# A change to a kernel

A Trainium2 kernel in raw Bass. Each change is traced through the code before it is run; then its result is given, and at the end why.

## The reference

~~~python
import numpy as np
import jax
import jax.numpy as jnp
def _softmax(x, axis=-1):
    return jax.nn.softmax(x, axis=axis)
def _gelu(x):
    return jax.nn.gelu(x, approximate=True)
def _silu(x):
    return jax.nn.silu(x)
def _sigmoid(x):
    return jax.nn.sigmoid(x)
def _layernorm(x, axis=-1, eps=1e-05):
    m = jnp.mean(x, axis=axis, keepdims=True)
    v = jnp.var(x, axis=axis, keepdims=True)
    return (x - m) / jnp.sqrt(v + eps)
def _scatter_add(tgt, idx, src, axis=0):
    return tgt.at[idx].add(src)
def _segment_sum(src, seg, n):
    return jax.ops.segment_sum(src, seg, n)
kernel_name = 'mk_rec_standalone_d1_rec_r8_120f6f'
def setup_inputs(seed: int=0):
    np.random.seed(seed)
    _w = jnp.asarray
    def _rec_inputs():
        import jax
        import jax.numpy as jnp
        _rk = jax.random.key(seed)
        r_x = -0.000611745 + 1.00059 * jax.random.normal(jax.random.fold_in(_rk, 1), (2048, 39, 16), jnp.float32)
        return r_x
    r_x = _rec_inputs()
    def _L0_rec_setup():
        import jax, jax.numpy as jnp
        import numpy as np
        key = jax.random.key(seed)
        k1, k2, k3 = jax.random.split(key, 3)
        B, M, D = (512, 39, 16)
        H = [128, 128]
        x = jax.random.normal(k1, (B, M, D), dtype=jnp.float32)
        W0 = jax.random.normal(k2, (1, M * M, H[0]), dtype=jnp.float32) * 0.05
        W1 = jax.random.normal(k3, (1, M * H[0], H[1]), dtype=jnp.float32) * 0.05
        return {'x': x, 'W0': W0, 'W1': W1}
    _L0_rec_all = _L0_rec_setup()
    _L0_rec_in = {k: v for k, v in _L0_rec_all.items() if k in ('W0', 'W1')}
    del _L0_rec_all
    return {'r_x': r_x, 'L0_rec_W0': _L0_rec_in['W0'], 'L0_rec_W1': _L0_rec_in['W1']}
def reference(r_x, L0_rec_W0, L0_rec_W1):
    import jax
    import jax.numpy as jnp
    def _L0_rec_ref(x, W0, W1):
        import jax, jax.numpy as jnp
        import numpy as np
        m = x.shape[1]
        x0 = x
        xk = x
        outs = []
        for W in (W0, W1):
            Hk = xk.shape[1]
            Hn = W.shape[-1]
            Wr = W.reshape(m, Hk, Hn)
            xk = jnp.einsum('bid,bjd,ijh->bhd', x0, xk, Wr)
            outs.append(xk)
        result = jnp.concatenate(outs, axis=1)
        return jnp.sum(result, axis=-1)
    y = _L0_rec_ref(r_x, L0_rec_W0, L0_rec_W1)
    return y
_drawn_inputs = setup_inputs
def setup_inputs(seed=0):
    import zlib
    import numpy as np
    out = dict(_drawn_inputs(seed))
    spreads = {}
    factors = {}
    for name, (base, spread) in spreads.items():
        noise = np.random.default_rng([zlib.crc32(name.encode()), seed]).standard_normal(out[name].shape)
        drawn = base * np.exp(spread * noise) if base else spread * noise
        out[name] = jnp.asarray(drawn.astype(out[name].dtype))
    for name, factor in factors.items():
        out[name] = (out[name] * factor).astype(out[name].dtype)
    return out
~~~

## The kernel

This version passes the check below.

~~~python
from contextlib import ExitStack
import numpy as np
import concourse.bass as bass
from concourse import mybir
F32 = mybir.dt.float32
F32R = mybir.dt.float32r
ALU = mybir.AluOpType
COPY = mybir.ActivationFunctionType.Copy
SQUARE = mybir.ActivationFunctionType.Square
P = 128
B, M, D = 2048, 39, 16
H = 128
GC = 512
NG = B * D // GC
TILES = 7
FULL = TILES - 1
LEFT = range(18, 30)
LEFT_HI, LEFT_HI2, LEFT_LO = 0, M, 2 * M
NQ = GC // P
BQ = P // D
MI = M + 1
CB = 8
NB = CB * GC // D
NCH = NG // CB
LO_ROW = 64
LO_AT = 2 * M
REP = (0, 2, 4)
LOADED = (1, 3, 5)
WHOLE = (1, 3)
SPLIT = (0, 2, 4, 5)
POOL_PROD = (1, 3)
DVE_PROD = (0, 2, 4, 5)
POOL_LOW = (2, 5)
DVE_LOW = (0, 4, FULL)
HIGHS = (*SPLIT, FULL)
ORDER = (*HIGHS, *WHOLE)
MAINS = [0, 1, 2, 3, None, 4, 5, FULL]
NW = 4
PIECES = -(-M // NW)
STEPS = len(MAINS)
SLOT = {0: 0, 2: 1, "turn": 2, 4: 3}
FILL_AT = {1: ("turn",), 4: (0, 2), 5: (4,)}
RING = 4
G_AT = {4: (0, 1), 5: (2,), 6: (3,)}
XSB = 4
PPG = 2
def pair_slots():
    left = set(LEFT)
    cap = [FULL * len(range(v, P, M)) for v in range(M)]
    own = {(i, i): i for i in range(M) if i not in left}
    for i in range(M):
        for s in range(1, (M + 1) // 2):
            j = (i + s) % M
            own[min(i, j), max(i, j)] = i
    count = [0] * M
    for v in own.values():
        count[v] += 1
    for v in range(M):
        while count[v] < cap[v]:
            back, queue, found = {v: None}, [v], None
            while queue and found is None:
                a = queue.pop(0)
                for u in range(M):
                    if u not in back and own[min(u, a), max(u, a)] == u:
                        back[u] = a
                        queue.append(u)
                        if count[u] > cap[u]:
                            found = u
                            break
            u = found
            while back[u] is not None:
                a = back[u]
                own[min(u, a), max(u, a)] = a
                u = a
            count[found] -= 1
            count[v] += 1
    assert count == cap
    free = {v: [(t, m) for t in range(FULL) for m in range(v, P, M)] for v in range(M)}
    slots = [(*free[v].pop(), v, i + j - v) for (i, j), v in sorted(own.items())]
    for i in LEFT:
        slots += [(FULL, r + i, i, i) for r in (LEFT_HI, LEFT_HI2, LEFT_LO)]
    return slots
def build(nc, xa, xb, xd, w0a, w0b, w1, sel, ident, out):
    with ExitStack() as ctx:
        def sb(name, shape, dt=F32):
            return ctx.enter_context(nc.sbuf_tensor(name, shape, dt))
        def sem(name):
            return ctx.enter_context(nc.semaphore(name))
        w0h = sb("w0h", [P, len(HIGHS), H], F32R)
        w0l = sb("w0l", [P, len(HIGHS), H], F32R)
        w0w = sb("w0w", [P, len(WHOLE), H])
        selr = sb("selr", [P, len(REP), P], F32R)
        w1h = sb("w1h", [P, M, H], F32R)
        w1l = sb("w1l", [P, M, H], F32R)
        gh = sb("gh", [P, MI, NB], F32R)
        gl = sb("gl", [P, MI, NB], F32R)
        xs = sb("xs", [P, XSB, GC])
        xhl = sb("xhl", [P, 2, GC], F32R)
        xr = sb("xr", [P, len(LOADED), GC])
        f = sb("f", [P, RING, GC])
        fh = sb("fh", [P, RING, GC], F32R)
        fl = sb("fl", [P, len(SPLIT), GC], F32R)
        fw = sb("fw", [P, len(WHOLE), GC])
        x1 = sb("x1", [P, 2, GC])
        x1th = sb("x1th", [P, NQ, H], F32R)
        x1tl = sb("x1tl", [P, NQ, H], F32R)
        xdr = sb("xdr", [P, 2, NQ, MI])
        xdhl = sb("xdhl", [P, 2, NQ, 2, MI], F32R)
        xbd = sb("xbd", [P, 2, NQ, 2, BQ, MI], F32R)
        outs = sb("outs", [P, 2, NB])
        idn = sb("idn", [P, P])
        ring = ctx.enter_context(nc.psum_tensor("ring", [P, RING, GC], F32))
        acc = ctx.enter_context(nc.psum_tensor("acc", [P, 2, GC], F32))
        pg = ctx.enter_context(nc.psum_tensor("pg", [P, 2, GC], F32))
        f_flat = f[:, :, :].rearrange("p s c -> p (s c)")
        x1_flat = x1[:, :, :].rearrange("p s c -> p (s c)")
        sel_raw = f_flat[:, 0:len(REP) * P]
        w0a_raw = f_flat[:, 2 * GC:2 * GC + TILES * H]
        w0b_raw = x1_flat[:, 0:TILES * H]
        consts_in = sem("consts_in")
        ident_in = sem("ident_in")
        sel_ready = sem("sel_ready")
        w0_sum = sem("w0_sum")
        w0_high = sem("w0_high")
        w0_ready = sem("w0_ready")
        xbd_zero = sem("xbd_zero")
        w1_in = sem("w1_in")
        w1_high = sem("w1_high")
        w1_ready = sem("w1_ready")
        xs_in = [sem(f"xs_in{n}") for n in range(XSB)]
        x_high = sem("x_high")
        x_low = sem("x_low")
        xr_in = [sem("xr_in0"), sem("xr_in1")]
        xd_in = [sem("xd_in0"), sem("xd_in1")]
        xd_high = sem("xd_high")
        xd_low = sem("xd_low")
        xbd_in = [sem("xbd_in0"), sem("xbd_in1")]
        rep_done = sem("rep_done")
        prod_dve = sem("prod_dve")
        prod_pool = sem("prod_pool")
        high_done = sem("high_done")
        low_dve = sem("low_dve")
        low_pool = sem("low_pool")
        main_done = sem("main_done")
        x1_ready = sem("x1_ready")
        turned = sem("turned")
        x1t_high = sem("x1t_high")
        x1t_low = sem("x1t_low")
        g_done = sem("g_done")
        g_high = sem("g_high")
        g_low = sem("g_low")
        fin_done = sem("fin_done")
        out1_ready = sem("out1_ready")
        out2_ready = sem("out2_ready")
        outs_dma = sem("outs_dma")
        def tile_n(g, t):
            return TILES * g + t + 1
        def nth_of(tiles, g, t):
            return len(tiles) * g + tiles.index(t) + 1
        def nth(j, gi, bufs):
            return CB // bufs * j + gi // bufs + 1
        def wait_product(eng, g, t):
            if t in POOL_PROD:
                eng.wait_ge(prod_pool, nth_of(POOL_PROD, g, t))
            else:
                eng.wait_ge(prod_dve, nth_of(DVE_PROD, g, t))
        def wait_high(eng, g, t):
            eng.wait_ge(high_done, nth_of(HIGHS, g, t))
        def wait_low(eng, g, t):
            if t in POOL_LOW:
                eng.wait_ge(low_pool, nth_of(POOL_LOW, g, t))
            else:
                eng.wait_ge(low_dve, nth_of(DVE_LOW, g, t))
        def buf(gi, t):
            return (len(HIGHS) * gi + HIGHS.index(t)) % RING
        def before(t):
            n = HIGHS.index(t) - RING
            return (0, HIGHS[n]) if n >= 0 else (-1, HIGHS[n + len(HIGHS)])
        def wait_f_free(eng, g, gi, t, first):
            if t in WHOLE:
                if not (first and gi == 0):
                    eng.wait_ge(main_done, tile_n(g - 1, t))
                return
            dg, dt = before(t)
            if not (first and gi == 0 and dg < 0):
                wait_high(eng, g + dg, dt)
                wait_low(eng, g + dg, dt)
        def g_at(gi, q):
            b0 = ((gi - 1) % CB) * (NB // CB) + q * BQ
            return slice(b0, b0 + BQ)
        def g_psum(q):
            return pg[:, q % 2, 0:BQ * MI].rearrange("p (b i) -> p i b", b=BQ)
        block = ctx.enter_context(nc.Block())
        @block.sync
        def _(sp):
            def load_x(j, gi):
                sp.dma_start(xs[:, gi % XSB, :], xa[CB * j + gi]).then_inc(xs_in[gi % XSB], 16)
            def load_right(g, first_slot, slots):
                to = slice(first_slot, first_slot + slots)
                sp.dma_start(xr[:, to, :], xb[g, :, to, :]).then_inc(xr_in[first_slot], 16)
            def load_xd(j, gi):
                sp.dma_start(xdr[:, gi % 2, :, :], xd[CB * j + gi]).then_inc(xd_in[gi % 2], 16)
            def w1_load(p):
                n = min(NW, M - NW * p)
                if p:
                    sp.wait_ge(w1_ready, p)
                sp.dma_start(outs[:, :, :].rearrange("p a b -> p (a b)")[:, 0:n * H],
                             w1[:, NW * p * H:(NW * p + n) * H])\
                  .then_inc(w1_in if p < PIECES - 1 else outs_dma, 16)
            def blocks(g, gi, first):
                sp.wait_ge(xd_low, g + 1)
                if first:
                    sp.wait_ge(xbd_zero, 1)
                s = gi % 2
                for b in range(BQ):
                    rows = slice(D * b, D * b + D)
                    sp.dma_start(xbd[rows, s, :, :, b, :].rearrange("p q s i -> p (q s) i").bitcast(F32),
                                 xdhl[rows, s, :, :, :].rearrange("p q s i -> p (q s) i").bitcast(F32))\
                      .then_inc(xbd_in[s], 16)
            def send(c):
                sp.wait_ge(out1_ready, c + 1)
                sp.wait_ge(out2_ready, c + 1)
                sp.dma_start(out[c], outs[:, :, :]).then_inc(outs_dma, 16)
            def chunk(j, first, last):
                for gi in range(CB):
                    g = CB * j + gi
                    if not (first and gi == 0):
                        sp.wait_ge(main_done, TILES * g)
                    if not (last and gi + XSB - 1 >= CB):
                        load_x(j, gi + XSB - 1)
                    if not (last and gi == CB - 1):
                        wait_product(sp, g, LOADED[1])
                        wait_product(sp, g, LOADED[2])
                        load_right(g + 1, 1, 2)
                    blocks(g, gi, first and gi < 2)
                    if not (last and gi + 2 >= CB):
                        load_xd(j, gi + 2)
                        wait_product(sp, g + 1, LOADED[0])
                        load_right(g + 2, 0, 1)
                    if gi == 2 and not first:
                        send(j - 1)
                    if first:
                        for p in range(PPG * gi + 1, min(PPG * (gi + 1) + 1, PIECES)):
                            w1_load(p)
            load_x(0, 0)
            sp.dma_start(sel_raw, sel).then_inc(consts_in, 16)
            sp.dma_start(w0a_raw, w0a).then_inc(consts_in, 16)
            sp.dma_start(w0b_raw, w0b).then_inc(consts_in, 16)
            load_right(0, 0, 1)
            load_right(0, 1, 2)
            load_xd(0, 0)
            load_xd(0, 1)
            sp.dma_start(idn[:, :], ident).then_inc(ident_in, 16)
            load_x(0, 1)
            load_x(0, 2)
            w1_load(0)
            wait_product(sp, 0, LOADED[0])
            load_right(1, 0, 1)
            chunk(0, True, False)
            with sp.Fori(1, NCH - 1) as j:
                chunk(j, False, False)
            chunk(NCH - 1, False, True)
            send(NCH - 1)
            sp.wait_ge(outs_dma, 16 * (NCH + 1))
        @block.tensor
        def _(pe):
            def fill_rep(g, gi, t, first):
                if not (first and gi == 0):
                    wait_product(pe, g - 1, t)
                if t == 0:
                    pe.wait_ge(x_low, g + 1)
                nc.tensor.matmul(ring[:, SLOT[t], :], selr[:, REP.index(t), :], xhl[:, gi % 2, :],
                                 start=True, stop=True).then_inc(rep_done, 1)
            def fill_turn(g, gi, fresh):
                pe.wait_ge(x1_ready, g + 1)
                if not fresh:
                    pe.wait_ge(x1t_low, g)
                for q in range(NQ):
                    last = nc.tensor.transpose(ring[:, SLOT["turn"], q * H:(q + 1) * H],
                                               x1[:, gi % 2, q * P:(q + 1) * P], idn[:, :])
                last.then_inc(turned, 1)
            def main(g, gi, t, fresh):
                if t == 0 and not fresh:
                    pe.wait_ge(x1_ready, g - 1)
                o = acc[:, gi % 2, :]
                if t in WHOLE:
                    wait_product(pe, g, t)
                    nc.tensor.matmul(o, w0w[:, WHOLE.index(t), :], fw[:, WHOLE.index(t), :], start=False, stop=False)\
                      .then_inc(main_done, 1)
                    return
                wait_high(pe, g, t)
                wait_low(pe, g, t)
                s = buf(gi, t)
                wh, wl = w0h[:, HIGHS.index(t), :], w0l[:, HIGHS.index(t), :]
                if t < FULL:
                    nc.tensor.matmul(o, wh, fh[:, s, :], start=t == 0, stop=False)
                    nc.tensor.matmul(o, wl, fh[:, s, :], start=False, stop=False)
                    nc.tensor.matmul(o, wh, fl[:, SPLIT.index(t), :], start=False, stop=False).then_inc(main_done, 1)
                else:
                    nc.tensor.matmul(o, wl, fh[:, s, :], start=False, stop=True).then_inc(main_done, 1)
            def g_tile(j, g, gi, q, fresh, after_final):
                s = gi % 2
                if q == 0:
                    pe.wait_ge(x1t_low, g + 1)
                    pe.wait_ge(xbd_in[s], 16 * BQ * nth(j, gi, 2))
                    if after_final is not None:
                        pe.wait_ge(out2_ready, after_final)
                if not (fresh and q < 2):
                    pe.wait_ge(g_low, NQ * g + q - 1)
                o = pg[:, q % 2, 0:BQ * MI]
                xh = xbd[:, s, q, 0, :, :].rearrange("p b i -> p (b i)")
                xl = xbd[:, s, q, 1, :, :].rearrange("p b i -> p (b i)")
                nc.tensor.matmul(o, x1th[:, q, :], xh, start=True, stop=False)
                nc.tensor.matmul(o, x1th[:, q, :], xl, start=False, stop=False)
                nc.tensor.matmul(o, x1tl[:, q, :], xh, start=False, stop=True).then_inc(g_done, 1)
            def final(c):
                pe.wait_ge(g_low, CB * NQ * (c + 1))
                pe.wait_ge(w1_ready, PIECES)
                o = pg[:, 0, 0:NB]
                for i in range(M):
                    nc.tensor.matmul(o, w1h[:, i, :], gh[:, i, :], start=i == 0, stop=False)
                    nc.tensor.matmul(o, w1l[:, i, :], gh[:, i, :], start=False, stop=False)
                    last = nc.tensor.matmul(o, w1h[:, i, :], gl[:, i, :], start=False, stop=i == M - 1)
                last.then_inc(fin_done, 1)
            def chunk(j, first, last):
                for gi in range(CB):
                    g = CB * j + gi
                    for k in range(STEPS):
                        if k in FILL_AT:
                            for what in FILL_AT[k]:
                                if what == "turn":
                                    if not (first and gi == 0):
                                        fill_turn(g - 1, gi - 1, first and gi == 1)
                                elif not (last and gi == CB - 1):
                                    fill_rep(g + 1, gi + 1, what, first)
                        if MAINS[k] is not None:
                            main(g, gi, MAINS[k], first and gi < 2)
                        if not (first and gi == 0):
                            for q in G_AT.get(k, ()):
                                g_tile(j, g - 1, gi - 1, q, first and gi == 1,
                                       j if gi == 1 and not first else None)
                        if k == 0 and gi == 1 and not first:
                            final(j - 1)
            pe.wait_ge(sel_ready, 1)
            fill_rep(0, 0, 0, True)
            fill_rep(0, 0, 2, True)
            fill_rep(0, 0, 4, True)
            pe.wait_ge(w0_ready, 3)
            pe.wait_ge(ident_in, 16)
            chunk(0, True, False)
            with pe.Fori(1, NCH - 1) as j:
                chunk(j, False, False)
            chunk(NCH - 1, False, True)
            fill_turn(NG - 1, CB - 1, False)
            for q in range(NQ):
                g_tile(NCH - 1, NG - 1, CB - 1, q, False, None)
            final(NCH - 1)
        @block.scalar
        def _(act):
            def high(g, gi, t, first):
                s = buf(gi, t)
                dg, dt = before(t)
                if not (first and gi == 0 and dg < 0):
                    act.wait_ge(main_done, tile_n(g + dg, dt))
                if t < FULL:
                    wait_product(act, g, t)
                    nc.scalar.activation(fh[:, s, :], f[:, s, :], COPY).then_inc(high_done, 1)
                else:
                    wait_f_free(act, g, gi, t, first)
                    nc.scalar.activation(f[96:P, s, :], xs[96:P, gi % XSB, :], SQUARE)
                    nc.scalar.activation(fh[:, s, :], xs[:, gi % XSB, :], SQUARE).then_inc(high_done, 1)
            def x1_out(g, gi):
                act.wait_ge(main_done, tile_n(g, FULL))
                nc.scalar.activation(x1[:, gi % 2, :], acc[:, gi % 2, :], COPY).then_inc(x1_ready, 1)
            def x_split(j, gi, first):
                g = CB * j + gi
                act.wait_ge(xs_in[gi % XSB], 16 * nth(j, gi, XSB))
                if not first:
                    act.wait_ge(rep_done, len(REP) * (g - 1))
                nc.scalar.activation(xhl[:, gi % 2, :], xs[:, gi % XSB, :], COPY).then_inc(x_high, 1)
            def xd_split(j, gi, first):
                g = CB * j + gi
                act.wait_ge(xd_in[gi % 2], 16 * nth(j, gi, 2))
                if not first:
                    act.wait_ge(xbd_in[gi % 2], 16 * BQ * (nth(j, gi, 2) - 1))
                nc.scalar.activation(xdhl[:, gi % 2, :, 0, :], xdr[:, gi % 2, :, :], COPY).then_inc(xd_high, 1)
            def turned_high(g, gi):
                act.wait_ge(turned, g + 1)
                nc.scalar.activation(x1th[:, :, :],
                                     ring[:, SLOT["turn"], :].rearrange("p (q h) -> p q h", h=H), COPY)\
                  .then_inc(x1t_high, 1)
            def g_high_part(g, gi, q, freed):
                act.wait_ge(g_done, NQ * g + q + 1)
                if q == 0 and freed is not None:
                    act.wait_ge(fin_done, freed)
                    act.wait_ge(out1_ready, freed)
                nc.scalar.activation(gh[:, :, g_at(gi + 1, q)], g_psum(q), COPY).then_inc(g_high, 1)
            def final_out(c):
                act.wait_ge(fin_done, c + 1)
                act.wait_ge(outs_dma, 16 * (c + 1))
                nc.scalar.activation(outs[:, 1, :], pg[:, 0, 0:NB], COPY).then_inc(out2_ready, 1)
            def w1_piece(p):
                n = min(NW, M - NW * p)
                if p < PIECES - 1:
                    act.wait_ge(w1_in, 16 * (p + 1))
                else:
                    act.wait_ge(outs_dma, 16)
                nc.scalar.activation(w1h[:, NW * p:NW * p + n, :],
                                     outs[:, :, :].rearrange("p a b -> p (a b)")[:, 0:n * H], COPY)\
                  .then_inc(w1_high, 1)
            def chunk(j, first, last):
                for gi in range(CB):
                    g = CB * j + gi
                    prev = not (first and gi == 0)
                    more = not (last and gi == CB - 1)
                    piece = PPG * gi if first else PIECES
                    if prev and not (first and gi == 1):
                        g_high_part(g - 2, gi - 2, 3, None)
                    if prev:
                        x1_out(g - 1, gi - 1)
                    if more:
                        x_split(j, gi + 1, first and gi == 0)
                    if prev:
                        turned_high(g - 1, gi - 1)
                    high(g, gi, 4, first)
                    high(g, gi, 5, first)
                    high(g, gi, FULL, first)
                    if more:
                        xd_split(j, gi + 1, first and gi == 0)
                    if gi == 1 and not first:
                        final_out(j - 1)
                    if piece < PIECES:
                        w1_piece(piece)
                    if prev:
                        g_high_part(g - 1, gi - 1, 0, j if gi == 1 and not first else None)
                    if more:
                        high(g + 1, gi + 1, 0, False)
                    if prev:
                        g_high_part(g - 1, gi - 1, 1, None)
                    if more:
                        high(g + 1, gi + 1, 2, False)
                    if prev:
                        g_high_part(g - 1, gi - 1, 2, None)
                    if piece + 1 < PIECES:
                        w1_piece(piece + 1)
            x_split(0, 0, True)
            xd_split(0, 0, True)
            act.wait_ge(consts_in, 48)
            nc.scalar.activation(selr[:, :, :], sel_raw.rearrange("p (t m) -> p t m", m=P), COPY)\
              .then_inc(sel_ready, 1)
            act.wait_ge(w0_sum, 1)
            n = len(HIGHS)
            nc.scalar.activation(w0h[:, :, :], w0a_raw[:, 0:n * H].rearrange("p (t h) -> p t h", h=H), COPY)\
              .then_inc(w0_high, 1)
            nc.scalar.activation(w0l[:, n - 1, :], w0b_raw[:, (n - 1) * H:n * H], COPY).then_inc(w0_high, 1)
            high(0, 0, 0, True)
            high(0, 0, 2, True)
            chunk(0, True, False)
            with act.Fori(1, NCH - 1) as j:
                chunk(j, False, False)
            chunk(NCH - 1, False, True)
            g_high_part(NG - 2, CB - 2, 3, None)
            x1_out(NG - 1, CB - 1)
            turned_high(NG - 1, CB - 1)
            for q in range(NQ):
                g_high_part(NG - 1, CB - 1, q, None)
            final_out(NCH - 1)
        @block.vector
        def _(dve):
            def product(j, gi, t, first):
                g = CB * j + gi
                if t in REP:
                    dve.wait_ge(rep_done, nth_of(REP, g, t))
                    right = ring[:, SLOT[t], :]
                else:
                    dve.wait_ge(xr_in[min(LOADED.index(t), 1)], 16 * (g + 1))
                    right = xr[:, LOADED.index(t), :]
                wait_f_free(dve, g, gi, t, first)
                nc.vector.tensor_tensor(f[:, buf(gi, t), :], right, xs[:, gi % XSB, :], ALU.mult)\
                  .then_inc(prod_dve, 1)
            def low(g, gi, t):
                s = buf(gi, t)
                wait_high(dve, g, t)
                if t < FULL:
                    nc.vector.tensor_tensor(fl[:, SPLIT.index(t), :], f[:, s, :], fh[:, s, :], ALU.subtract)\
                      .then_inc(low_dve, 1)
                else:
                    nc.vector.tensor_tensor(fh[96:P, s, :], f[96:P, s, :], fh[96:P, s, :], ALU.subtract)\
                      .then_inc(low_dve, 1)
            def turned_low(g, gi):
                dve.wait_ge(x1t_high, g + 1)
                nc.vector.tensor_tensor(x1tl[:, :, :],
                                        ring[:, SLOT["turn"], :].rearrange("p (q h) -> p q h", h=H),
                                        x1th[:, :, :], ALU.subtract).then_inc(x1t_low, 1)
            def g_low_part(g, gi, q):
                dve.wait_ge(g_high, NQ * g + q + 1)
                nc.vector.tensor_tensor(gl[:, :, g_at(gi + 1, q)], g_psum(q), gh[:, :, g_at(gi + 1, q)],
                                        ALU.subtract).then_inc(g_low, 1)
            def chunk(j, first, last):
                for gi in range(CB):
                    g = CB * j + gi
                    prev = not (first and gi == 0)
                    more = not (last and gi == CB - 1)
                    if prev and not (first and gi == 1):
                        g_low_part(g - 2, gi - 2, 3)
                    product(j, gi, 4, first)
                    product(j, gi, 5, first)
                    if prev:
                        turned_low(g - 1, gi - 1)
                    low(g, gi, 4)
                    if more:
                        product(j, gi + 1, 0, False)
                        product(j, gi + 1, 2, False)
                    low(g, gi, FULL)
                    if prev:
                        g_low_part(g - 1, gi - 1, 0)
                        g_low_part(g - 1, gi - 1, 1)
                    if more:
                        low(g + 1, gi + 1, 0)
                    if prev:
                        g_low_part(g - 1, gi - 1, 2)
            dve.wait_ge(consts_in, 48)
            n = len(SPLIT)
            nc.vector.tensor_tensor(w0a_raw[:, 0:n * H], w0a_raw[:, 0:n * H], w0b_raw[:, 0:n * H],
                                    ALU.add).then_inc(w0_sum, 1)
            nc.vector.tensor_tensor(w0w[:, :, :],
                                    w0a_raw[:, (n + 1) * H:TILES * H].rearrange("p (t h) -> p t h", h=H),
                                    w0b_raw[:, (n + 1) * H:TILES * H].rearrange("p (t h) -> p t h", h=H),
                                    ALU.add).then_inc(w0_ready, 1)
            dve.wait_ge(w0_high, 2)
            nc.vector.tensor_tensor(w0l[:, 0:n, :], w0a_raw[:, 0:n * H].rearrange("p (t h) -> p t h", h=H),
                                    w0h[:, 0:n, :], ALU.subtract).then_inc(w0_ready, 1)
            last = w0b_raw[:, n * H:(n + 1) * H]
            nc.vector.tensor_tensor(last, last, w0l[:, n, :], ALU.subtract).then_inc(w0_sum, 1)
            dve.wait_ge(w0_sum, 2)
            nc.vector.tensor_tensor(w0l[:, n, :], last, w0h[:, n, :], ALU.add).then_inc(w0_ready, 1)
            dve.wait_ge(w0_ready, 3)
            dve.wait_ge(sel_ready, 1)
            product(0, 0, 0, True)
            product(0, 0, 2, True)
            low(0, 0, 0)
            chunk(0, True, False)
            with dve.Fori(1, NCH - 1) as j:
                chunk(j, False, False)
            chunk(NCH - 1, False, True)
            g_low_part(NG - 2, CB - 2, 3)
            turned_low(NG - 1, CB - 1)
            for q in range(NQ):
                g_low_part(NG - 1, CB - 1, q)
        @block.gpsimd
        def _(pool):
            def product(j, gi, t, first):
                g = CB * j + gi
                pool.wait_ge(xr_in[min(LOADED.index(t), 1)], 16 * (g + 1))
                pool.wait_ge(xs_in[gi % XSB], 16 * nth(j, gi, XSB))
                wait_f_free(pool, g, gi, t, first)
                nc.gpsimd.tensor_tensor(fw[:, WHOLE.index(t), :], xr[:, LOADED.index(t), :], xs[:, gi % XSB, :],
                                        ALU.mult).then_inc(prod_pool, 1)
            def low(g, gi, t):
                s = buf(gi, t)
                wait_high(pool, g, t)
                nc.gpsimd.tensor_tensor(fl[:, SPLIT.index(t), :], f[:, s, :], fh[:, s, :], ALU.subtract)\
                  .then_inc(low_pool, 1)
            def x_split(g, gi):
                pool.wait_ge(x_high, g + 1)
                nc.gpsimd.tensor_tensor(xhl[LO_ROW:P, gi % 2, :], xs[LO_ROW:P, gi % XSB, :],
                                        xhl[LO_ROW:P, gi % 2, :], ALU.subtract).then_inc(x_low, 1)
            def xd_split(g, gi):
                pool.wait_ge(xd_high, g + 1)
                nc.gpsimd.tensor_tensor(xdhl[:, gi % 2, :, 1, :], xdr[:, gi % 2, :, :], xdhl[:, gi % 2, :, 0, :],
                                        ALU.subtract).then_inc(xd_low, 1)
            def w1_piece(p):
                n = min(NW, M - NW * p)
                pool.wait_ge(w1_high, p + 1)
                nc.gpsimd.tensor_tensor(w1l[:, NW * p:NW * p + n, :],
                                        outs[:, :, :].rearrange("p a b -> p (a b)")[:, 0:n * H]
                                        .rearrange("p (n h) -> p n h", h=H),
                                        w1h[:, NW * p:NW * p + n, :], ALU.subtract).then_inc(w1_ready, 1)
            def first_out(c):
                pool.wait_ge(g_low, CB * NQ * (c + 1))
                pool.wait_ge(outs_dma, 16 * (c + 1))
                nc.gpsimd.tensor_tensor(outs[:, 0, :], gh[:, M, :], gl[:, M, :], ALU.add)\
                  .then_inc(out1_ready, 1)
            def chunk(j, first, last):
                for gi in range(CB):
                    g = CB * j + gi
                    more = not (last and gi == CB - 1)
                    piece = PPG * gi if first else PIECES
                    product(j, gi, 3, first)
                    if more:
                        wait_product(pool, g, 3)
                        x_split(g + 1, gi + 1)
                        pool.wait_ge(x_low, g + 2)
                    low(g, gi, 5)
                    if piece < PIECES:
                        w1_piece(piece)
                    if more:
                        product(j, gi + 1, 1, False)
                        xd_split(g + 1, gi + 1)
                    if gi == 1 and not first:
                        first_out(j - 1)
                    if more:
                        low(g + 1, gi + 1, 2)
                    if piece + 1 < PIECES:
                        w1_piece(piece + 1)
            nc.gpsimd.memset(xbd[:, :, :, :, :, :].rearrange("p u q s b i -> p (u q s b i)").bitcast(F32), 0.0)\
              .then_inc(xbd_zero, 1)
            pool.wait_ge(xbd_zero, 1)
            x_split(0, 0)
            pool.wait_ge(x_low, 1)
            xd_split(0, 0)
            product(0, 0, 1, True)
            low(0, 0, 2)
            chunk(0, True, False)
            with pool.Fori(1, NCH - 1) as j:
                chunk(j, False, False)
            chunk(NCH - 1, False, True)
            first_out(NCH - 1)
def kernel(r_x, L0_rec_W0, L0_rec_W1):
    import concourse.bacc as bacc
    from concourse.bass_utils import run_bass_kernel_spmd
    x = np.asarray(r_x)
    w0 = np.asarray(L0_rec_W0).reshape(M, M, H)
    w1 = np.asarray(L0_rec_W1).reshape(M, H, H)
    xt = x.transpose(1, 0, 2).reshape(M, NG, GC)
    xa = np.ascontiguousarray(xt[np.arange(P) % M].transpose(1, 0, 2))
    xo = np.ones((B * D, MI), x.dtype)
    xo[:, 0:M] = x.transpose(0, 2, 1).reshape(B * D, M)
    xd = np.ascontiguousarray(xo.reshape(NG, NQ, P, MI).transpose(0, 2, 1, 3))
    right = np.zeros((FULL, P), np.int64)
    w0a = np.zeros((P, TILES, H), w0.dtype)
    w0b = np.zeros((P, TILES, H), w0.dtype)
    sel = np.zeros((P, len(REP), P), np.float32)
    for t, m, i, j in pair_slots():
        if t < FULL or not LEFT_HI2 <= m < LEFT_LO:
            w0a[m, ORDER.index(t)] = w0[i, j]
        if i != j or (t == FULL and LEFT_HI2 <= m < LEFT_LO):
            w0b[m, ORDER.index(t)] = w0[j, i]
        if t < FULL:
            right[t, m] = j
        if t in REP:
            sel[j, REP.index(t), m] = 1.0
            sel[LO_AT + j, REP.index(t), m] = 1.0
    xb = np.ascontiguousarray(xt[right[list(LOADED)]].transpose(2, 1, 0, 3))
    arrays = {
        "xa": xa, "xb": xb, "xd": xd,
        "w0a": w0a.reshape(P, TILES * H), "w0b": w0b.reshape(P, TILES * H),
        "w1": np.ascontiguousarray(w1.transpose(1, 0, 2)).reshape(P, M * H),
        "sel": sel.reshape(P, len(REP) * P), "ident": np.eye(P, dtype=np.float32),
    }
    nc = bacc.Bacc("TRN2", target_bir_lowering=False, num_devices=1)
    args = [nc.dram_tensor(f"{n}_dram", a.shape, F32, kind="ExternalInput").ap() for n, a in arrays.items()]
    out = nc.dram_tensor("out_dram", (NCH, P, 2, NB), F32, kind="ExternalOutput").ap()
    build(nc, *args, out)
    r = run_bass_kernel_spmd(nc, [{f"{n}_dram": a for n, a in arrays.items()}], core_ids=[0])
    got = r.results[0]["out_dram"]
    return np.ascontiguousarray(got.transpose(0, 3, 2, 1)).reshape(B, 2 * H)
~~~

## The check

Each version is built for the chip and then run in the instruction-level simulator with its race detector on. The run must end, and the outputs must be finite and agree with the reference within bounds. A version can fail by a data race, a semaphore race, a deadlock, NaN or inf, wrong values, a read of memory that it has not written, or a refusal by the build. The simulator fills memory that was never written with NaN and refuses most reads of bytes that still belong to an earlier tile.

## Change 1, to the kernel above

~~~diff
--- before.py
+++ after.py
@@ -39,9 +39,9 @@
 PIECES = -(-M // NW)
 STEPS = len(MAINS)
 SLOT = {0: 0, 2: 1, "turn": 2, 4: 3}
-FILL_AT = {1: ("turn",), 4: (0, 2), 5: (4,)}
+FILL_AT = {1: ("turn",), 3: (0, 2), 5: (4,)}
 RING = 4
-G_AT = {4: (0, 1), 5: (2,), 6: (3,)}
+G_AT = {4: (0, 1), 6: (2,), 7: (3,)}
 XSB = 4
 PPG = 2
 def pair_slots():
@@ -225,7 +225,7 @@
                 for gi in range(CB):
                     g = CB * j + gi
                     if not (first and gi == 0):
-                        sp.wait_ge(main_done, TILES * g)
+                        sp.wait_ge(main_done, tile_n(g, 0))
                     if not (last and gi + XSB - 1 >= CB):
                         load_x(j, gi + XSB - 1)
                     if not (last and gi == CB - 1):
@@ -414,10 +414,10 @@
                     prev = not (first and gi == 0)
                     more = not (last and gi == CB - 1)
                     piece = PPG * gi if first else PIECES
+                    if prev:
+                        x1_out(g - 1, gi - 1)
                     if prev and not (first and gi == 1):
                         g_high_part(g - 2, gi - 2, 3, None)
-                    if prev:
-                        x1_out(g - 1, gi - 1)
                     if more:
                         x_split(j, gi + 1, first and gi == 0)
                     if prev:
@@ -459,8 +459,8 @@
             with act.Fori(1, NCH - 1) as j:
                 chunk(j, False, False)
             chunk(NCH - 1, False, True)
+            x1_out(NG - 1, CB - 1)
             g_high_part(NG - 2, CB - 2, 3, None)
-            x1_out(NG - 1, CB - 1)
             turned_high(NG - 1, CB - 1)
             for q in range(NQ):
                 g_high_part(NG - 1, CB - 1, q, None)
@@ -501,9 +501,9 @@
                     g = CB * j + gi
                     prev = not (first and gi == 0)
                     more = not (last and gi == CB - 1)
+                    product(j, gi, 4, first)
                     if prev and not (first and gi == 1):
                         g_low_part(g - 2, gi - 2, 3)
-                    product(j, gi, 4, first)
                     product(j, gi, 5, first)
                     if prev:
                         turned_low(g - 1, gi - 1)
~~~

### Trace

1. The hunks, in the diff's order:
- `FILL_AT`: the fills of ring slots 0 and 1 (t = 0, 2) for group g+1 move from k=4 to k=3, ahead of `main(g,3)`.
- `G_AT`: g_tile parts 2 and 3 (pg banks 0 and 1) move from k=5, 6 to k=6, 7. Part 3 now follows `main(FULL)`.
- SP: the wait rises from main_done 7g to `tile_n(g, 0)` = 7g+1.
- ACT, body and tail: `x1_out` now precedes `g_high_part(...,3)`.
- DVE: `product(4)` now precedes `g_low_part(g-2,3)`.

2. Fills at k=3. `fill_rep(g+1,0)` waits for product(g,0) and for x_low g+2, and the fill of 2 waits for product(g,2). Both products come from DVE's trip g-1. Can x_low depend on main(g,3), now behind the fill? Pool's trip g runs product(g,3), whose `wait_f_free` needs `tile_n(g-1, 3)`, an earlier trip. It then runs `x_split(g+1)`, which needs ACT's x_split(g+1). ACT reaches that after x1_out(g-1) and g_high(g-2,3), both served by PE's trip g-1. No cycle. The slots were last read by the products waited for, and rep_done still counts 0, 2, 4 within each group.

3. xhl reuse: ACT's x_split(g+1) waits for `len(REP) * (g - 1)` with its own g raised by one, that is 3g. This covers all fills of group g-1, the last user of that half. Earlier fills do not weaken it.

4. g_tile part 3 at k=7: which reuse relied on its place before main FULL? blocks(g) rewrites xbd[g%2], read by g_tile(g-2), whose part 3 is issued in PE trip g-1 after main(g-1,FULL). Under the old wait of 7g alone the DMA could overtake that read. The new wait 7g+1 needs main(g,0), issued after it. The Trainium skill's TensorE page states that MATMULs start and complete in program order, so this main's increment covers part 3. For g=2: g_tile(0) runs in PE trip 1 and SP waits for 15, which main(2,0) gives. For g=63: g_tile(61,3) is in trip 62 and the wait is 442, from main(63,0). Closed by `tile_n(g, 0)`.

5. x1th and x1tl are also read by part 3. turned_high(g) waits for `turned` g+1, raised by transposes at k=1 of trip g+1, after part 3 of g-1 in the PE stream. turned_low follows x1t_high. Closed.

6. Does the stronger SP wait make a cycle? main(g,0) needs xs of g (loaded in SP trip g-3), xr slots 1 and 2 of g-1 (trip g-2), xd of g and xr slot 0 of g (trip g-2), and blocks(g-2) for ACT's g_high(g-2,0), which precedes high(g,0). Nothing comes from SP trip g. In the first chunk, w1 piece 2gi is loaded in SP trip gi-1; ACT's second piece of trip gi comes after high(g+1,0) and high(g+1,2), and SP's trip gi needs only main(g,0), already free to run. `load_x` overwrites xs[(g-1)%4], whose readers all feed mains of g-1; a later wait is safer.

7. PE trip g from k=4: parts 0 and 1 need g_low 4(g-1)-1 and 4(g-1); the latter is g_low(g-2,3). DVE gives it after product(g,4), which needs the fill at k=5 of trip g-1 and high/low(g-1,5), all earlier. Part 2 at k=6 needs g_low(g-1,0): DVE does product(g+1,0), product(g+1,2) and low(FULL) first, fed by the k=3 fills. Part 3 at k=7 needs g_low(g-1,1). ACT's g_high(1) precedes high(g+1,2), and that high needs main(g,4) at k=5. ACT's g_high(2) needs k=6, whose main(5) needs Pool low(5), behind x_split only. All advance.

8. Chunk boundary, g=8j+1: `final(j-1)` after main(g,0) waits for g_low 32j, the part 3 of 8j-1. ACT issues its high after x1_out(8j); DVE its low after product(g,4), filled in trip 8j. final writes pg bank 0, whose last reader g_low covers. Part 0 at k=4 still waits for out2_ready j. No deadlock or bank conflict.

9. ACT swap: x1_out needs main FULL(g-1), which does not wait for g_high(g-2,3). acc and pg are separate banks. g_low still waits for its own g_high, so the two readers of pg stay ordered. Tail: x1_out(63), g_high(62,3) from k=7 of trip 63, turned_high(63); DVE's g_low(62,3) and turned_low match.

10. No operand, shape or arithmetic order inside an acc group changes. The riskiest access is the xbd rewrite against the later part 3, closed by `tile_n(g, 0)`. The forecast is a pass.

Verdict before the run: it passes the check (chance of passing: 93 in 100).

### Result

The version passed the check.

## Why change 1 passed

A near version failed with a data race:

~~~text
RaceCondition: Single-core race (core 0)
WRITE(xbd) without proper synchronization with prior op READ(xbd) which is PE instruction #2948, but this WRITE is only synchronized with PE instructions through #2945. The current op is SDMA packets on HWDGE queue of SP (qSPDynamicHW) engines 0,1,2,3,4,5,6,7,8,9,10,11,12,13,14,15 (#781 on engine 0).
Prior Instruction I-2675 :  PE Matmult out=[dt.float32@pg_set+512:[[1024, 128], [1, 320]]] in=[dt.float32r@xbd_set+4480:[[5120, 128], [1, 320]], dt.float32r@x1tl_set+384:[[512, 128], [1, 128]]] start_tensor_calc=False stop_tensor_calc=True tile_size=(128, 128) tile_position=(0, 0)  update:S[g_done]++1
[cut]
~~~

From that version to this one:

~~~diff
--- before.py
+++ after.py
@@ -226,5 +226,5 @@
                     g = CB * j + gi
                     if not (first and gi == 0):
-                        sp.wait_ge(main_done, TILES * g)
+                        sp.wait_ge(main_done, tile_n(g, 0))
                     if not (last and gi + XSB - 1 >= CB):
                         load_x(j, gi + XSB - 1)
~~~

The riskiest access is the rewrite of `xbd` by `blocks(g)`. It fills half `g % 2`, last read by `g_tile` for group g-2 in PE trip g-1. Under the new `G_AT`, part 3 sits at k=7, and `main` for FULL is issued before it in that step. A wait for `TILES * g` is met by that main, so it leaves the three part-3 matmuls uncovered. `tile_n(g, 0)` is one more: it needs the increment of `main(g, 0)`, issued after part 3. By the Trainium skill's TensorE page, matmuls start and complete in program order, so that increment covers the reads.

The near version's message shows this pair. Offset 4480 is 2560 + 3·640: half 1, q=3, high block; `x1tl` at 384 is also q=3, and `pg` at 512 is bank 1. This is the last matmul of part 3, #2948. The DMA was ordered only through #2945, which the three part-3 matmuls place at main FULL. The only differing line is the SP wait.

The earlier passing kernel could keep `TILES * g` because part 3 stood at k=6, ahead of main FULL. The deciding rule comes from the code's counts, the page's completion order and the message.

On a chip. No chip run of this version is shown, and a pass in the simulator leaves that open.

The trace in hindsight. The forecast was right. Step 4 decided it: it named the old wait's gap and closed it with 7g+1, and 15 and 442 recount correctly. The near run confirms that gap.

Step 7 has one false phrase, "behind x_split only": Pool's `low(g, gi, 5)` also follows `product(j, gi, 3, first)` and itself waits for `high(g, gi, 5)`. Neither needs the part 3 issued in trip g, so the conclusion stands.

Step 6 also has a false phrase, "SP's trip gi needs only main(g,0)". Before it loads piece 2gi+1, that trip also waits for products 3 and 5 of g, for `xd_low`, in trips 0 and 1 for `xbd_zero`, for product 1 of g+1 and for `w1_ready`. None of these waits for ACT's second piece of trip gi, so no cycle follows.

The pass settles, for the simulator, the doubts of steps 6 to 8 about a cycle from the stronger wait, the later parts and the chunk boundary. No step rested on left-out lines.

To carry over. When PE reads of a DMA-filled buffer are moved past the matmul whose count releases the refill, recount that wait so that it names a matmul issued after the last read.
